# A change to a kernel

A Trainium2 kernel in raw Bass. Each change is traced through the code before it is run; then its result is given, and at the end why.

## The inputs

From the reference program:

~~~python
kernel_name = 'mk_recurrent_d1_jaxref_r4_e06a55'
~~~

The reference program's inputs, by name, type and shape:

~~~text
L0_attn_x: float32 [2, 2048, 256]
L0_attn_Wq: float32 [256, 256]
L0_attn_bq: float32 [256]
L0_attn_Wk: float32 [256, 256]
L0_attn_bk: float32 [256]
L0_attn_Wv: float32 [256, 256]
L0_attn_bv: float32 [256]
L0_attn_Wo: float32 [256, 256]
L0_attn_bo: float32 [256]
L0_attn_relative_k: float32 [511, 16]
L0_attn_relative_v: float32 [511, 16]
L0_ffn_in_proj_w: float32 [768, 256]
L0_ffn_in_proj_b: float32 [768]
L0_ffn_out_proj_w: float32 [256, 256]
L0_ffn_out_proj_b: float32 [256]
L0_ffn_ln1_g: float32 [256]
L0_ffn_ln1_b: float32 [256]
L0_ffn_ln2_g: float32 [256]
L0_ffn_ln2_b: float32 [256]
L0_ffn_wg: float32 [256, 8]
L0_ffn_w1: float32 [8, 256, 1024]
L0_ffn_b1: float32 [8, 1024]
L0_ffn_w2: float32 [8, 1024, 256]
L0_ffn_b2: float32 [8, 256]
~~~

## The kernel

This version passes the check below. Parts that the changes do not touch are left out, as marked.

~~~python
from contextlib import ExitStack
import concourse.bass as bass
from concourse import mybir
F32 = mybir.dt.float32
# ... lines 5 to 10 stand in the diff
AX_X = mybir.AxisListType.X
ds = bass.ds
P = 128
B, L, D = 2, 2048, 256
TOK = B * L
NT = TOK // P
H, DK = 16, 16
HH = H // 2
NC = B * 2
NI = L // P
W = HH * P
MAXLEN = 256
REL = 2 * MAXLEN - 1
EPS = 1e-5
FH, FHD = 4, 64
E, FF, CAP = 8, 1024, TOK // 8
# ... lines 27 to 34 stand in the diff
TSW = SPAN - 7
TVU = SPAN - P + 1
# ... lines 37 to 43 stand in the diff
START = 1
def start_counts(nc, sems):
    with nc.Block() as block:
        @block.sync
        def _(sp):
            for s in sems.values():
                sp.sem_inc(s, START)
def phase_project(nc, ins, dr, sem, sb, ps):
# ... lines 52 to 55 left out
    cst = sb("cst1", [P, C_N])
# ... lines 57 to 72 left out
    tp = ps("tp", [P, 2, CH * P])
# ... lines 74 to 77 left out
    S = {n: sem("a_" + n) for n in (
        "weights xload stats aggr eps std rstd normed kept tp_done xT proj qf p0 r1 p1 p2 hi lo cmm cf c0 cr1 c1 c2 vmm vout "
        "imm iout qstore0 qstore1 cstore vstore selc tabl tabl2").split()}
    start_counts(nc, S)
    with nc.Block() as block:
        @block.sync
        def _(sp):
# ... lines 85 to 90 left out
            for n, row in ((0, REL - 1), (1, 0)):
                src = bass.AP(ins["rk"].tensor, row * DK, [[1, DK], [0, HH], [1, 1]])
# ... lines 93 to 98 left out
            sp.dma_start(tk[:, mid + REL:SPAN],
                         bass.AP(rkT.tensor, REL - 1, [[REL, DK], [0, P], [1, 1]])).then_inc(S["tabl"], 16)
            tv, rv = dr["tv"], ins["rv"]
            sp.dma_start(tv[0:lo, :], bass.AP(rv.tensor, 0, [[0, lo], [1, DK]])).then_inc(S["tabl"], 16)
            sp.dma_start(tv[lo:mid, :], rv).then_inc(S["tabl"], 16)
            sp.dma_start(tv[mid:mid + REL, :], rv).then_inc(S["tabl"], 16)
            sp.dma_start(tv[mid + REL:SPAN, :],
                         bass.AP(rv.tensor, (REL - 1) * DK, [[0, P], [1, DK]])).then_inc(S["tabl"], 16)
            xv = ins["x"].rearrange("(c a p) n -> p c a n", a=CH, p=P)
            with sp.Fori(0, NCH // 2) as h:
                for u in range(2):
                    ch = h * 2 + u
                    sp.wait_ge(S["kept"], START + h * 2)
                    sp.dma_start(xc[:, u], xv[:, ds(ch, 1)].rearrange("p c a n -> p (c a) n")).then_inc(S["xload"], 16)
                    for n in range(4):
                        ready = ch * 4 + n + 1
# ... lines 115 to 122 stand in the diff
                                d = dr["qp"][ds(row, CH), q, :].rearrange("i (p l) -> p i l", l=P)
                                sp.dma_start(d, pair[:, n, q, :].rearrange("p (i l) -> p i l", l=P)).then_inc(S[f"qstore{n % 2}"], 16)
                            sp.wait_ge(S["c2"], START + ch * 2 + n + 1)
                            for q in range(PARTS):
                                for cl in range(2):
                                    d = dr["cs"][ds(row, CH), cl, q, :, :].rearrange("i h l -> h i l")
                                    sp.dma_start(d, cpart[cl * HH:(cl + 1) * HH, q, :].rearrange("h (i l) -> h i l", l=P)).then_inc(S["cstore"], 16)
                    sp.wait_ge(S["vout"], START + ch * CH + CH)
                    sp.dma_start(dr["v"].rearrange("(c a p) n -> p c a n", a=CH, p=P)[:, ds(ch, 1)].rearrange("p c a n -> p (c a) n"),
# ... lines 132 to 138 stand in the diff
        def _(dve):
            dve.wait_ge(S["weights"], START + 16 * 10)
            for n in range(2):
                nc.vector.tensor_scalar(selc[:, n, :], cst[:, C_HEAD:C_HEAD + HH], tc2[:, n:n + 1], None, ALU.mult).then_inc(S["selc"], 1)
            with dve.Fori(0, NCH // 2) as h:
                for u in range(2):
# ... lines 145 to 159 left out
                    for a in range(CH):
                        nc.vector.tensor_scalar(xnc[:, a, :], xc[:, u, a, :], mv[:, a, 0:1], rstd[:, a:a + 1],
                                                ALU.subtract, ALU.mult).then_inc(S["normed"], 1)
# ... lines 163 to 169 stand in the diff
                        else:
                            nc.vector.tensor_scalar(qf[:, n % 2, :], pq[:, n % 2, :], bqk[:, n:n + 1], DK ** -0.5,
                                                    ALU.add, ALU.mult).then_inc(S["qf"], 1)
                        dve.wait_ge(S["p0"], START + k + 1)
                        nc.vector.tensor_tensor(res[:], qf[:, n % 2, :], part[:, n % 2, 0, :], ALU.subtract).then_inc(S["r1"], 1)
                        if n < 2:
                            dve.wait_ge(S["hi"], START + ch * 2 + n + 1)
                            nc.vector.tensor_tensor(pair[:, n, 1, :], qf[:, n, :], pair[:, n, 0, :], ALU.subtract).then_inc(S["lo"], 1)
                        dve.wait_ge(S["p1"], START + k + 1)
                        nc.vector.tensor_tensor(part[:, n % 2, 2, :], res[:], part[:, n % 2, 1, :], ALU.subtract).then_inc(S["p2"], 1)
# ... lines 180 to 202 left out
        def _(act):
# ... lines 204 to 218 left out
        def _(pool):
# ... lines 220 to 223 left out
        def _(pe):
# ... lines 225 to 227 left out
            with pe.Fori(0, NCH) as ch:
                pe.wait_ge(S["normed"], START + ch * CH + CH)
                pe.wait_ge(S["xT"], START + ch * 2)
                for k in range(2):
                    for a in range(CH):
                        last = nc.tensor.transpose(tp[:, k, a * P:(a + 1) * P], xnc[:, a, k * P:(k + 1) * P], ident)
                last.then_inc(S["tp_done"], 1)
                pe.wait_ge(S["xT"], START + ch * 2 + 2)
                for n in range(4):
                    w, half = (wq, n) if n < 2 else (wk, n - 2)
                    pe.wait_ge(S["qf"], START + ch * 4 + (n - 1 if n > 1 else 0))
                    for k in range(2):
                        last = nc.tensor.matmul(pq[:, n % 2, :], w[:, k, half * P:(half + 1) * P], xT[:, k, :],
# ... lines 241 to 247 left out
                for a in range(CH):
                    pe.wait_ge(S["vout"], START + ch * CH + a)
                    for k in range(2):
                        last = nc.tensor.matmul(pv[:], xT[:, k, a * P:(a + 1) * P], wv[:, k, :], start=(k == 0), stop=(k == 1))
                    last.then_inc(S["vmm"], 1)
                    pe.wait_ge(S["iout"], START + ch * CH + a)
                    for c in range(2):
                        n = 512 if c == 0 else 256
                        for k in range(2):
                            last = nc.tensor.matmul(pi[:, c, 0:n], xT[:, k, a * P:(a + 1) * P], wi[:, k, c * 512:c * 512 + n],
                                                    start=(k == 0), stop=(k == 1))
                    last.then_inc(S["imm"], 1)
def phase_pairs(nc, ins, dr, sem, sb, ps):
# ... lines 261 to 263 left out
    cst = sb("cst2", [P, P])
# ... lines 265 to 269 left out
    pv_ = sb("pvp", [P, 2, 2, D])
# ... lines 271 to 278 left out
    tp = ps("tp2", [P, 2, 2, P])
# ... lines 280 to 282 left out
    S = {n: sem("b_" + n) for n in (
        "weights prod0 prod1 s0 s1 max diff exp sum rec prob vprod o tp oT proj z0 z1 stats aggr eps std rstd n0 n1 y1 kept "
        "ty y1T logit lout zset zeroed").split()}
# ... lines 286 to 325 left out
                    nc.vector.tensor_tensor(s[:, :, c, :], s[:, :, c, :], r[:], ALU.mult).then_inc(S["prob"], 1)
# ... lines 327 to 418 left out
    cst = sb("cst3", [P, C_N])
    mx, rec = sb("mx", [P, NT]), sb("rec", [P, NT])
# ... lines 421 to 423 left out
    loc, idx, keep, slot = sb("loc", [P, NT]), sb("idx", [P, NT]), sb("keep", [P, NT]), sb("slot", [P, NT])
# ... lines 425 to 495 left out
def phase_experts(nc, ins, dr, sem, sb, ps):
    CK = FF // P
    w1 = sb("w1e", [P, 2, CK, D])
    w2 = sb("w2e", [P, 2, CK, D])
    b1 = sb("b1e", [P, 2, CK])
    b2 = sb("b2e", [1, 2, D])
# ... lines 502 to 508 left out
    pw, pb, tp, py = ps("pw", [P, 2, 512]), ps("pb", [1, 512]), ps("tpe", [P, 2, CAP]), ps("pye", [P, 2, 512])
    S = {n: sem("d_" + n) for n in "load0 load1 const ones wmm bmm wout bout tp xT ymm yout stored".split()}
    with nc.Block() as block:
# ... lines 512 to 526 left out
        def _(pe):
            pe.wait_ge(S["const"], 16)
            pe.wait_ge(S["ones"], 1)
            for e in range(E):
# ... lines 531 to 543 left out
                for k in range(2):
                    for c in range(CK):
                        last = nc.tensor.matmul(pw[:, k, 0:D], w1[:, u, c, k * P:(k + 1) * P], w2[:, u, c, :],
# ... lines 547 to 559 left out
        def _(dve):
# ... lines 561 to 569 left out
        def _(act):
# ... lines 571 to 584 left out
def phase_gate(nc, ins, dr, sem, sb, ps):
    y1_all, gate, back_u = dr["y1_all"], dr["gate"], dr["back_u"]
    yg = sb("yg", [P, NT, D])
    g2, b2 = sb("g2", [P, D]), sb("b2ln", [P, D])
# ... lines 589 to 591 left out
    S = {n: sem("e_" + n) for n in "weights gathered z stats aggr eps std rstd n0 n1 n2 exp one rec out stored".split()}
    with nc.Block() as block:
        @block.sync
        def _(sp):
# ... lines 596 to 602 left out
        def _(pool):
# ... lines 604 to 607 left out
        def _(dve):
            dve.wait_ge(S["weights"], 32)
            dve.wait_ge(S["gathered"], 16 * NT)
            for h in range(NT // 4):
# ... lines 612 to 640 left out
                nc.vector.tensor_tensor(ez[:], z[:], ez[:], ALU.mult).then_inc(S["out"], 1)
        @block.scalar
        def _(act):
            for h in range(NT // 4):
# ... lines 645 to 647 left out
                if h:
                    act.wait_ge(S["stored"], 16 * h)
                nc.scalar.activation(ez[:], z[:], ACT.Exp, scale=-1.0).then_inc(S["exp"], 1)
def tile_at(i, k):
    if k >= 0:
        over = (i + k) // NI
        return (i + k) % NI, (2 * over if k < 3 else over + 1)
# ... lines 655 to 664 stand in the diff
    vrow = sb("vrow", [P, 4, HH * DK])
    vt = sb("vt", [P, 2, HH, 32])
# ... lines 667 to 672 stand in the diff
    cst = sb("cst6", [P, C_TRI])
    spp = ps("spp", [P, 2, 2, HH, 64])
# ... lines 675 to 703 stand in the diff
            for q in range(16):
# ... lines 705 to 760 stand in the diff
                                    start=True, stop=True)
        last.then_inc(S["mbp"], 1)
    def fold(pe, gg):
        pe.wait_ge(S["rom"], START + gg + 1)
        pe.wait_ge(S["pvs"], START + gg + 1)
        pe.wait_ge(S["normed"], START + gg)
        for h in range(HH):
            nc.tensor.matmul(otp[:, 0, :].rearrange("p (b l) -> p b l", b=16), cst[:, C_FOLD + 112 - 16 * h:C_FOLD + 240 - 16 * h],
                             rom[:, :, h, :], start=(h == 0), stop=False)
        for q in range(2):
            nc.tensor.matmul(otp[:, 0, :], cst[:, C_PICK + 64 - 64 * q:C_PICK + 192 - 64 * q], pvs[:, q, :],
                             start=False, stop=(q == 1))
        for q in range(2):
# ... lines 774 to 779 stand in the diff
        def _(sp):
            sp.dma_start(cst[:], ins["consts"][:, 0:C_TRI]).then_inc(S["tables"], 16)
# ... lines 782 to 997 stand in the diff
    x, g, y = sb("x6", [P, 2, CH, D]), sb("g6", [P, 2, CH, D]), sb("y6", [P, 2, CH, D])
    pp = ps("p6", [P, CH, 512])
    S = {n: sem("g_" + n) for n in "weights load0 load1 proj biased gated out store0 store1".split()}
    xv, gv, ov = (t.rearrange("(c a p) n -> p c a n", a=CH, p=P) for t in (ins["x"], dr["g"], ins["out"]))
    with nc.Block() as block:
        @block.sync
        def _(sp):
            sp.dma_start(wo[:], ins["woAT"].rearrange("(k p) n -> p k n", p=P)).then_inc(S["weights"], 16)
            sp.dma_start(bo[:], ins["boA"].partition_broadcast(P)).then_inc(S["weights"], 16)
            for ch in range(NCH):
# ... lines 1008 to 1017 left out
        def _(pe):
            pe.wait_ge(S["weights"], 32)
            for ch in range(NCH):
# ... lines 1021 to 1024 left out
                for a in range(CH):
                    for half in range(2):
                        last = nc.tensor.matmul(pp[:, a, 0:D], ot[:, u, half, a, :], wo[:, half, :], start=(half == 0), stop=(half == 1))
                last.then_inc(S["proj"], 1)
        @block.vector
        def _(dve):
# ... lines 1031 to 1042 left out
        def _(act):
            for ch in range(NCH):
                act.wait_ge(S["out"], ch + 1)
                act.dma_start(ov[:, ch], y[:, ch % 2]).then_inc(S[f"store{ch % 2}"], 16)
            for u in range(2):
                act.wait_ge(S[f"store{u}"], 16 * (NCH // 2))
def build(nc, ins):
    def dram(name, shape, dt=F32):
        return nc.dram_tensor(name, shape, dt, kind="Internal").ap()
    def scoped(ctx):
        def sb(name, shape, dt=F32):
            return ctx.enter_context(nc.sbuf_tensor(name, shape, dt))
        def ps(name, shape, dt=F32):
# ... lines 1056 to 1063 stand in the diff
        "tk": dram("key_table", [DK, SPAN]),
        "tv": dram("value_table", [SPAN, DK]),
        "disp": dram("dispatched", [TOK, D]),
        "yexp": dram("expert_rows", [TOK, D]),
        "g": dram("gate_rows", [TOK, D]),
        "ot": dram("attention_out", [NC * NI, P, P]),
    }
    with ExitStack() as whole:
        def sem(name):
            return whole.enter_context(nc.semaphore(name))
        with ExitStack() as gate_scope:
            sb, _ = scoped(gate_scope)
            dr["xn_all"] = dr["y1_all"] = sb("xn_all", [P, NT, D])
            dr["logits"] = sb("logits", [P, NT, E])
            dr["gate"] = sb("gate", [P, NT])
            dr["slot_u"], dr["back_u"] = sb("slot_u", [P, NT], U32), sb("back_u", [P, NT], U32)
            with ExitStack() as first:
                sb, _ = scoped(first)
# ... lines 1082 to 1092 left out
def kernel(**inputs):
# ... lines 1094 to 1099 left out
    def columns(b):
        return half_heads(b[None, :]).reshape(2, P).T
    consts = np.zeros((P, C_N), np.float32)
    p = np.arange(P)
    consts[p, C_ID + p] = 1
    consts[p, C_FOLD + 112 + p % 16] = 1
    for c in range(4):
        for d in range(DK):
            consts[32 * c + d, C_PICK + 64 + 16 * c + d] = 1
            consts[32 * c + DK, C_DEN + 64 + 16 * c + d] = 1
    consts[p, C_MASK + p // 16] = 1
    consts[p, C_MASKV + 7 - p // 16] = 1
    consts[:, C_TRI:C_TRI + P] = p[:, None] < p[None, :]
    consts[:, C_ONE:C_ONE + P] = 1
# ... lines 1114 to 1119 stand in the diff
        "wiT": a["L0_ffn_in_proj_w"].T, "woT": a["L0_ffn_out_proj_w"].T, "woAT": a["L0_attn_Wo"].T,
        "bqk": np.concatenate([columns(a["L0_attn_bq"]), columns(a["L0_attn_bk"])], 1),
        "bv": a["L0_attn_bv"], "bi": a["L0_ffn_in_proj_b"], "bo_f": a["L0_ffn_out_proj_b"], "boA": a["L0_attn_bo"],
        "rk": a["L0_attn_relative_k"], "rkT": a["L0_attn_relative_k"].T,
# ... lines 1124 to 1130 stand in the diff
    for name, v in host.items():
        arrays["in_" + name] = np.ascontiguousarray(v)
        ins[name] = nc.dram_tensor("in_" + name, v.shape, mybir.dt.from_np(v.dtype), kind="ExternalInput").ap()
    ins["out"] = nc.dram_tensor("out", (TOK, D), F32, kind="ExternalOutput").ap()
    build(nc, ins)
    r = run_bass_kernel_spmd(nc, [arrays], core_ids=[0])
    return r.results[0]["out"].reshape(B, L, D)
~~~

## The check

Each version is built for the chip and then run in the instruction-level simulator with its race detector on. The run must end, and the outputs must be finite and agree with the reference within bounds. A version can fail by a data race, a semaphore race, a deadlock, NaN or inf, wrong values, a read of memory that it has not written, or a refusal by the build. The simulator fills memory that was never written with NaN and refuses most reads of bytes that still belong to an earlier tile.

## Change 1, to the kernel above

~~~diff
--- before.py
+++ after.py
@@ -5,6 +5,7 @@
 BF16 = mybir.dt.bfloat16
 FP16 = mybir.dt.float16
 U32 = mybir.dt.uint32
+U16 = mybir.dt.uint16
 I32 = mybir.dt.int32
 ALU = mybir.AluOpType
 ACT = mybir.ActivationFunctionType
@@ -27,8 +28,12 @@
 CH = 4
 NCH = NT // CH
 BAND, HI, LO = 0, 1, 2
-KS = [0, 1, 2, -1, -2, -3, -4, -5, -6, 3, 4, 5, 6, 7, 8, 9]
-NB = 9
+USE = [0, 3, 1, 4, 2, 5, -1, 6, -2, 7, -3, 8, 9, -4, -5, -6]
+NX = 3
+LAST = USE[-NX:]
+SCORE = LAST + USE[:-NX]
+BANDS = [k for k in USE if k < 3]
+NB = len(BANDS)
 LOWEST = -6 * P - (P - 1)
 HIGHEST = 2 * P + (P - 1)
 SPAN = HIGHEST - LOWEST + 1
@@ -37,7 +42,9 @@
 TERMS = 6
 PARTS = 3
 QROWS = TERMS * DK
-ROWS = QROWS + PARTS
+ROWS = QROWS + 2 * PARTS
+K_PARTS = (0, 0, 0, 1, 1, 2)
+Q_PARTS = (0, 1, 2, 0, 1, 0)
 PAIRS = [(0, 0), (0, 1), (1, 0)]
 C_ID, C_FOLD, C_PICK, C_DEN, C_MASK, C_MASKV, C_TRI, C_ONE, C_HEAD, C_IOTA, C_CAPE = 0, 128, 368, 560, 752, 760, 768, 896, 1024, 1032, 1040
 C_N = 1048
@@ -115,8 +122,8 @@
                         sp.wait_ge(S["p2"], START + ready)
                         dst = dr["qs"] if n < 2 else dr["ks"]
                         row = (ch // 4) * (2 * NI) + (n % 2) * NI + (ch % 4) * CH
-                        for q in range(PARTS):
-                            d = dst[ds(row, CH), q * W * DK:(q + 1) * W * DK].rearrange("i (p l) -> p i l", l=P)
+                        for u6, q in enumerate(Q_PARTS if n < 2 else K_PARTS):
+                            d = dst[ds(row, CH), u6 * W * DK:(u6 + 1) * W * DK].rearrange("i (p l) -> p i l", l=P)
                             sp.dma_start(d, part[:, n % 2, q, :].rearrange("p (i l) -> p i l", l=P)).then_inc(S[f"qstore{n % 2}"], 16)
                         if n < 2:
                             for q in range(2):
@@ -132,7 +139,7 @@
                                  vs[:]).then_inc(S["vstore"], 16)
             sp.wait_ge(S["tabl"], START + 16 * 8)
             for n in range(2):
-                sp.wait_ge(S[f"qstore{n}"], START + 128 * NCH)
+                sp.wait_ge(S[f"qstore{n}"], START + 224 * NCH)
             sp.wait_ge(S["cstore"], START + 16 * 12 * NCH)
             sp.wait_ge(S["vstore"], START + 16 * NCH)
         @block.vector
@@ -163,7 +170,7 @@
                     for n in range(4):
                         k = ch * 4 + n
                         dve.wait_ge(S["proj"], START + k + 1)
-                        dve.wait_ge(S[f"qstore{n % 2}"], START + ch * 128 + (80 if n >= 2 else 0))
+                        dve.wait_ge(S[f"qstore{n % 2}"], START + ch * 224 + (128 if n >= 2 else 0))
                         dve.wait_ge(S["p2"], START + k)
                         if n < 2:
                             nc.vector.tensor_scalar(qf[:, n % 2, :], pq[:, n % 2, :], bqk[:, n:n + 1], None, ALU.add).then_inc(S["qf"], 1)
@@ -655,10 +662,10 @@
     inside = (i + k + NI) // NI
     return (i + k + NI) % NI, 1 - inside
 def phase_attend(nc, ins, dr, sem, sb, ps):
-    kst = sb("kst", [ROWS, NI, W], BF16)
-    slots = sb("slots", [P, NI, 2, HH, 64])
-    qst = sb("qst", [ROWS, 3, W], BF16)
-    qbd = sb("qbd", [P, 2, HH, P], FP16)
+    kt = sb("kt", [ROWS, 4, W], BF16)
+    slots = sb("slots", [P, NI + NX, 2, HH, 64])
+    qst = sb("qst", [ROWS, 2, W], BF16)
+    qbd = sb("qbd", [P, 2, 2, HH, P], FP16)
     tks = sb("tks", [P, 2, TSW], FP16)
     tvs = sb("tvs", [P, 2, TVU * DK], FP16)
     pp2 = sb("prob_parts", [P, 2, 2, 2, HH, 64], FP16)
@@ -667,6 +674,7 @@
     rc = sb("rc", [P, 3, DK])
     mx = sb("mxr", [P, 2, HH, 64])
     mb = sb("mb", [P, 2, HH, 64])
+    rom = sb("rom", [P, 16, HH, 8])
     mcol = sb("mcol", [P, 8])
     pvs = sb("pvs", [P, 2, P])
     otn = sb("otn", [P, P])
@@ -675,29 +683,36 @@
     ro = ps("ro", [P, 2, 8, HH, 8])
     pvp = ps("pvps", [P, 2, P])
     otp = ps("otp", [P, 2, P])
-    rom = mx[:].rearrange("p a h l -> p (a h l)").rearrange("p (b h l) -> p b h l", b=16, h=HH)
     mask = cst[:, C_MASK:C_MASK + 8]
     flat = slots[:].rearrange("p n a h l -> p (n a h l)")
     half_table = TVU * DK // 2
     tk_whole = flat[:, 0:TSW]
-    tv_whole = [flat[:, 2048:2048 + half_table]] * 2
+    tv_whole = flat[:, 2048:2048 + half_table]
+    NG = NC * NI
     S = {n: sem("f_" + n) for n in (
-        "tables preset kst q qbd_load qbd vrow0 vrow1 vrow2 vrow3 vt prob_hi prob_lo scored stored mxd turned mcol mbp mb sub prob used "
-        "split tables2 rom pvs folded rden normed otout").split()}
-    def scores(pe, gg, i, n, k, first):
-        if n == 0:
-            pe.wait_ge(S["q"], START + (gg + 1) * 16 * 4)
-            pe.wait_ge(S["qbd"], START + gg + 1)
-        if n < 2:
-            pe.wait_ge(S["mb"], START + gg)
+        "tables tables2 split preset k0 k1 k2 k3 q0 q1 qbd_load0 qbd_load1 qbd vrow0 vrow1 vrow2 vrow3 vt scored stored "
+        "mxd turned mcol mbp mb sub prob prob_hi prob_lo used rom pvs folded rden normed otout").split()}
+    def slot(g2, k):
+        if k in LAST:
+            return slots[:, LAST.index(k) * 2 + g2]
+        return slots[:, 2 * NX + USE.index(k)]
+    def used_before(gg, band):
+        return gg * NI + (USE.index(BANDS[band - 2]) + 1 if band >= 2 else 0)
+    def scores(pe, g, i, g2, m):
+        k = SCORE[m]
+        if m == 0:
+            pe.wait_ge(S[f"q{g2}"], START + (g // 2 + 1) * 48)
+            pe.wait_ge(S["qbd"], START + g + 1)
+        pe.wait_ge(S[f"k{m % 4}"], START + (g * 4 + m // 4 + 1) * 32)
+        if m < 2:
+            pe.wait_ge(S["mb"], START + g)
         else:
-            pe.wait_ge(S["stored"], START + gg * NI + n - 1)
-        j, cls = tile_at(i, k)
-        out = spp[:, n % 2]
+            pe.wait_ge(S["stored"], START + g * NI + m - 1)
+        out = spp[:, m % 2]
         def product(h):
             for half in range(2):
-                last = nc.tensor.matmul(out[:, half, h, :], kst[:, ds(j, 1), h * P:(h + 1) * P].rearrange("p a r -> p (a r)"),
-                                        qst[:, ds(cls, 1), h * P + half * 64:h * P + half * 64 + 64].rearrange("p a l -> p (a l)"),
+                last = nc.tensor.matmul(out[:, half, h, :], kt[:, m % 4, h * P:(h + 1) * P],
+                                        qst[:, g2, h * P + half * 64:h * P + half * 64 + 64],
                                         start=(h == 0), stop=(h == HH - 1), skip_group_check=True)
             return last
         def relative():
@@ -705,56 +720,52 @@
                 x0 = k * P - 8 * q - LOWEST - 7
                 for a, b in PAIRS:
                     nc.tensor.matmul(out[:, q // 8, :, (q % 8) * 8:(q % 8) * 8 + 8], tks[:, a, x0:x0 + P],
-                                     qbd[:, b, :, 8 * q:8 * q + 8], start=False, stop=False, skip_group_check=True)
+                                     qbd[:, g2, b, :, 8 * q:8 * q + 8], start=False, stop=False, skip_group_check=True)
         for h in range(HH - 1):
             product(h)
+        where_in_band(pe, i, k, relative)
+        product(HH - 1).then_inc(S["scored"], 1)
+    def where_in_band(pe, i, k, relative):
         if k == 0:
             relative()
-        elif -7 < k < 0:
-            with pe.If(i > -k - 1):
+        elif k in BANDS:
+            with pe.If(i > -k - 1 if k < 0 else i < NI - k):
                 relative()
-        elif k < 3:
-            with pe.If(i < NI - k):
-                relative()
-        product(HH - 1).then_inc(S["scored"], 1)
-    def values(pe, gg, i, n, k):
-        pe.wait_ge(S["prob"], START + gg * NI + n + 1)
-        pe.wait_ge(S["vt"], START + gg * NI + n + 1)
-        if n < NB:
-            pe.wait_ge(S["prob_lo"], START + gg * NB + n + 1)
-        if n == 0:
+    def values(pe, gg, i, g2, m):
+        k = USE[m]
+        pe.wait_ge(S["vt"], START + gg * NI + m + 1)
+        if k in BANDS:
+            pe.wait_ge(S["prob_lo"], START + gg * NB + BANDS.index(k) + 1)
+        else:
+            pe.wait_ge(S["prob"], START + gg * NI + m + 1)
+        if m == 0:
             pe.wait_ge(S["rom"], START + gg)
             pe.wait_ge(S["pvs"], START + gg)
         def relative():
+            parts = pp2[:, BANDS.index(k) % 2]
             for q in range(16):
                 u0 = k * P - 8 * q - 7 - LOWEST
                 for t, (a, b) in enumerate(PAIRS):
                     nc.tensor.matmul(ro[:, q // 8, q % 8, :, :], tvs[:, a, u0 * DK:(u0 + 8) * DK],
-                                     pp2[:, n % 2, b, q // 8, :, (q % 8) * 8:(q % 8) * 8 + 8],
-                                     start=(n == 0 and q % 8 == 0 and t == 0), stop=False, skip_group_check=True)
-        if k == 0:
-            relative()
-        elif -7 < k < 0:
-            with pe.If(i > -k - 1):
-                relative()
-        elif k < 3:
-            with pe.If(i < NI - k):
-                relative()
+                                     parts[:, b, q // 8, :, (q % 8) * 8:(q % 8) * 8 + 8],
+                                     start=(m == 0 and q % 8 == 0 and t == 0), stop=False, skip_group_check=True)
+        where_in_band(pe, i, k, relative)
         for h in range(HH):
             c, q = h % 4, h // 4
-            last = nc.tensor.matmul(pvp[32 * c:32 * c + 32, q, :].rearrange("p (a l) -> p a l", a=2), vt[:, n % 2, h, :],
-                                    slots[:, n, :, h, :], start=(n == 0 and q == 0), stop=(n == NI - 1),
+            last = nc.tensor.matmul(pvp[32 * c:32 * c + 32, q, :].rearrange("p (a l) -> p a l", a=2), vt[:, m % 2, h, :],
+                                    slot(g2, k)[:, :, h, :], start=(m == 0 and q == 0), stop=(m == NI - 1),
                                     skip_group_check=True)
         last.then_inc(S["used"], 1)
-    def turn_max(pe, gg):
-        pe.wait_ge(S["mxd"], START + (gg + 1) * NI)
-        pe.wait_ge(S["stored"], START + (gg + 1) * NI)
-        flat = mx[:].rearrange("p a h l -> p (a h l)")
+    def turn_max(pe, g):
+        pe.wait_ge(S["mxd"], START + (g + 1) * NI)
+        pe.wait_ge(S["stored"], START + (g + 1) * NI)
+        lanes = mx[:].rearrange("p a h l -> p (a h l)")
         tp = spp[:, 0].rearrange("p a h l -> p (a h l)")
         for c in range(8):
-            last = nc.tensor.transpose(tp[:, c * P:(c + 1) * P], flat[:, c * P:(c + 1) * P], cst[:, C_ID:C_ID + P])
+            last = nc.tensor.transpose(tp[:, c * P:(c + 1) * P], lanes[:, c * P:(c + 1) * P], cst[:, C_ID:C_ID + P])
         last.then_inc(S["turned"], 1)
-        pe.wait_ge(S["mcol"], START + gg + 1)
+    def spread_max(pe, g):
+        pe.wait_ge(S["mcol"], START + g + 1)
         bc = spp[:, 1].rearrange("p a h l -> p (a h l)")
         for c in range(8):
             last = nc.tensor.matmul(bc[:, c * P:(c + 1) * P], mcol[:, c:c + 1].to_broadcast([P, P]), cst[:, C_ID:C_ID + P],
@@ -774,6 +785,12 @@
             last = nc.tensor.matmul(otp[:, 1, :], cst[:, C_DEN + 64 - 64 * q:C_DEN + 192 - 64 * q], pvs[:, q, :],
                                     start=(q == 0), stop=(q == 1))
         last.then_inc(S["folded"], 1)
+    def over_groups(eng, body):
+        with eng.Fori(0, NG // 2 - 1) as t:
+            body(t * 2, 0, True)
+            body(t * 2 + 1, 1, True)
+        body(t * 0 + NG - 2, 0, True)
+        body(t * 0 + NG - 1, 1, False)
     start_counts(nc, S)
     with nc.Block() as block:
         @block.sync
@@ -782,216 +799,224 @@
             tk, tv = dr["tk"], dr["tv"]
             for l in range(8):
                 sp.dma_start(tk_whole[16 * l:16 * l + 16, :], tk[:, 7 - l:7 - l + TSW]).then_inc(S["tables"], 16)
-            sp.dma_start(tv_whole[0], bass.AP(tv.tensor, 0, [[DK, P], [1, TVU * DK // 2]])).then_inc(S["tables"], 16)
+            sp.dma_start(tv_whole, bass.AP(tv.tensor, 0, [[DK, P], [1, half_table]])).then_inc(S["tables"], 16)
             for n, row in ((1, REL - 1), (2, 0)):
-                src = bass.AP(ins["rv"].tensor, row * DK, [[0, P], [1, DK]])
-                sp.dma_start(rc[:, n, :], src).then_inc(S["tables"], 16)
+                sp.dma_start(rc[:, n, :], bass.AP(ins["rv"].tensor, row * DK, [[0, P], [1, DK]])).then_inc(S["tables"], 16)
             sp.wait_ge(S["split"], START + 4)
-            sp.dma_start(tv_whole[1], bass.AP(tv.tensor, TVU * DK // 2, [[DK, P], [1, TVU * DK // 2]])).then_inc(S["tables2"], 16)
-            def load_q(gg):
-                row = dr["qs"][ds(gg, 1), :]
-                at = 0
-                for parts in (3, 2, 1):
-                    rows = parts * DK
-                    src = row[:, 0:rows * W].rearrange("a (p n) -> p a n", n=W)
-                    sp.dma_start(qst[at:at + rows, :, :], src.to_broadcast([rows, 3, W])).then_inc(S["q"], 16)
-                    at += rows
-                sp.dma_start(qst[QROWS:ROWS, 1:3, :], dr["cs"][ds(gg, 1)].rearrange("a c q h l -> q (a c) (h l)")).then_inc(S["q"], 16)
+            sp.dma_start(tv_whole, bass.AP(tv.tensor, half_table, [[DK, P], [1, half_table]])).then_inc(S["tables2"], 16)
+            def load_q(g, g2):
+                row = dr["qs"][ds(g, 1), :].rearrange("a (p n) -> (a p) n", n=W)
+                sp.dma_start(qst[0:QROWS, g2, :], row).then_inc(S[f"q{g2}"], 16)
+                for cl in range(2):
+                    at = QROWS + cl * PARTS
+                    src = dr["cs"][ds(g, 1), cl].rearrange("a q h l -> (a q) (h l)")
+                    sp.dma_start(qst[at:at + PARTS, g2, :], src).then_inc(S[f"q{g2}"], 16)
                 for q in range(2):
-                    src = bass.AP(dr["qp"].tensor, (gg * 2 + q) * (DK * W), [[0, 8], [W, DK], [1, W]])
-                    sp.dma_start(qbd[:, q], src).then_inc(S["qbd_load"], 16)
-            def load_values(gg, i, c):
-                for n, k in enumerate(KS):
-                    j, _ = tile_at(i, k)
-                    if n < 4:
-                        sp.wait_ge(S["vt"], START + gg * NI)
-                    else:
-                        sp.wait_ge(S["vt"], START + gg * NI + n - 3)
-                    src = bass.AP(dr["v"].tensor, (c // 2) * (L * D) + (c % 2) * P + j * (P * D), [[D, P], [1, P]])
-                    sp.dma_start(vrow[:, n % 4, :], src).then_inc(S[f"vrow{n % 4}"], 16)
+                    src = bass.AP(dr["qp"].tensor, (g * 2 + q) * (DK * W), [[0, 8], [W, DK], [1, W]])
+                    sp.dma_start(qbd[:, g2, q], src).then_inc(S[f"qbd_load{g2}"], 16)
+            def load_key(g, i, m, scored):
+                j, cls = tile_at(i, SCORE[m])
+                if scored is not None:
+                    sp.wait_ge(S["scored"], scored)
+                row = dr["ks"][ds((g // NI) * NI + j, 1), :].rearrange("a (p n) -> (a p) n", n=W)
+                sp.dma_start(kt[0:QROWS, m % 4, :], row).then_inc(S[f"k{m % 4}"], 16)
+                src = ins["sel"][ds(cls, 1)].rearrange("a p n -> (a p) n")
+                sp.dma_start(kt[QROWS:ROWS, m % 4, :].bitcast(U16), src).then_inc(S[f"k{m % 4}"], 16)
+            def load_value(gg, i, m):
+                j, _ = tile_at(i, USE[m])
+                sp.wait_ge(S["vt"], START + gg * NI + max(m - 3, 0))
+                src = bass.AP(dr["v"].tensor, (gg // 32) * (L * D) + ((gg // NI) % 2) * P + j * (P * D), [[D, P], [1, P]])
+                sp.dma_start(vrow[:, m % 4, :], src).then_inc(S[f"vrow{m % 4}"], 16)
             def store(gg):
                 sp.wait_ge(S["normed"], START + gg + 1)
                 sp.dma_start(dr["ot"][ds(gg, 1)].rearrange("g p l -> p (g l)"), otn[:]).then_inc(S["otout"], 16)
-            with sp.Fori(0, NC) as c:
-                sp.wait_ge(S["scored"], START + c * (NI * NI))
-                sp.wait_ge(S["preset"], START + 4)
-                at = 0
-                for u, parts in enumerate((1, 1, 1, 2, 2, 3)):
-                    src = dr["ks"][ds(c * NI, NI), (parts - 1) * DK * W:parts * DK * W].rearrange("j (p n) -> p j n", n=W)
-                    sp.dma_start(kst[at:at + DK, :, :], src).then_inc(S["kst"], 16)
-                    at += DK
-                load_q(c * NI)
-                sp.wait_ge(S["scored"], START + c * (NI * NI) + NI)
-                load_q(c * NI + 1)
-                load_values(c * NI, c * 0, c)
-                with sp.Fori(1, NI - 1) as i:
-                    gg = c * NI + i
-                    sp.wait_ge(S["scored"], START + gg * NI + NI)
-                    load_q(gg + 1)
-                    store(gg - 1)
-                    load_values(gg, i, c)
-                store(c * NI + NI - 2)
-                load_values(c * NI + NI - 1, c * 0 + NI - 1, c)
-                store(c * NI + NI - 1)
-            sp.wait_ge(S["otout"], START + 16 * NC * NI)
+            load_q(0, 0)
+            for m in range(NI):
+                load_key(0, 0, m, START + m - 3 if m > 3 else None)
+            load_q(1, 1)
+            with sp.Fori(0, NG // 2 - 1) as t:
+                for u in range(2):
+                    gg = t * 2 + u
+                    sp.wait_ge(S["scored"], START + (gg + 1) * NI)
+                    for m in range(NI):
+                        load_value(gg, gg % NI, m)
+                        load_key(gg + 1, (gg + 1) % NI, m, START + (gg + 1) * NI + max(m - 3, 0))
+                        if m == 0:
+                            load_q(gg + 2, u)
+                    store(gg)
+            gg = t * 0 + NG - 2
+            for m in range(NI):
+                load_value(gg, gg % NI, m)
+                load_key(gg + 1, (gg + 1) % NI, m, START + (gg + 1) * NI + max(m - 3, 0))
+            store(gg)
+            for m in range(NI):
+                load_value(gg + 1, (gg + 1) % NI, m)
+            store(gg + 1)
+            sp.wait_ge(S["otout"], START + 16 * NG)
         @block.gpsimd
         def _(pool):
-            pool.wait_ge(S["preset"], START + 5)
+            pool.wait_ge(S["preset"], START + 3)
             pool.wait_ge(S["tables"], START + 16 * 12)
-            def diagonal(gg):
-                pool.wait_ge(S["qbd_load"], START + (gg + 1) * 32)
-                q = qbd[:].rearrange("p q h (b l) -> p (q h b) l", l=8)
+            def diagonal(g, g2):
+                pool.wait_ge(S[f"qbd_load{g2}"], START + (g // 2 + 1) * 32)
+                q = qbd[:, g2].rearrange("p q h (b l) -> p (q h b) l", l=8)
                 nc.gpsimd.tensor_tensor(q, q, mask.unsqueeze(1).to_broadcast([P, 2 * HH * 16, 8]), ALU.mult).then_inc(S["qbd"], 1)
-            def value_tiles(gg, i):
-                for n, k in enumerate(KS):
-                    j, cls = tile_at(i, k)
-                    pool.wait_ge(S["used"], START + gg * NI + (n - 1 if n else 0))
-                    pool.wait_ge(S[f"vrow{n % 4}"], START + (gg * 4 + n // 4 + 1) * 16)
-                    nc.gpsimd.tensor_tensor(vt[:, n % 2, :, 0:DK], vrow[:, n % 4, :].rearrange("p (h d) -> p h d", d=DK),
+            def body(gg, g2, more):
+                for m in range(NI):
+                    _, cls = tile_at(gg % NI, USE[m])
+                    pool.wait_ge(S[f"vrow{m % 4}"], START + (gg * 4 + m // 4 + 1) * 16)
+                    pool.wait_ge(S["used"], START + gg * NI + max(m - 1, 0))
+                    nc.gpsimd.tensor_tensor(vt[:, m % 2, :, 0:DK], vrow[:, m % 4, :].rearrange("p (h d) -> p h d", d=DK),
                                             rc[:, ds(cls, 1), :].to_broadcast([P, HH, DK]), ALU.add).then_inc(S["vt"], 1)
-            with pool.Fori(0, NC) as c:
-                diagonal(c * NI)
-                with pool.Fori(0, NI - 1) as i:
-                    diagonal(c * NI + i + 1)
-                    value_tiles(c * NI + i, i)
-                value_tiles(c * NI + NI - 1, NI - 1)
+                    if more and m == 7:
+                        diagonal(gg + 2, g2)
+            diagonal(0, 0)
+            diagonal(1, 1)
+            with pool.Fori(0, NG // 2 - 1) as t:
+                body(t * 2, 0, True)
+                body(t * 2 + 1, 1, True)
+            body(t * 0 + NG - 2, 0, False)
+            body(t * 0 + NG - 1, 1, False)
         @block.tensor
         def _(pe):
             pe.wait_ge(S["tables"], START + 16 * 12)
-            pe.wait_ge(S["preset"], START + 5)
+            pe.wait_ge(S["preset"], START + 3)
             pe.wait_ge(S["split"], START + 6)
-            with pe.Fori(0, NC) as c:
-                pe.wait_ge(S["kst"], START + c * 96 + 96)
-                for n, k in enumerate(KS):
-                    scores(pe, c * NI, c * 0, n, k, True)
-                turn_max(pe, c * NI)
-                with pe.Fori(0, NI - 1) as i:
-                    gg = c * NI + i
-                    for n, k in enumerate(KS):
-                        values(pe, gg, i, n, k)
-                        scores(pe, gg + 1, i + 1, n, k, False)
-                    turn_max(pe, gg + 1)
-                    fold(pe, gg)
-                for n, k in enumerate(KS):
-                    values(pe, c * NI + NI - 1, i * 0 + NI - 1, n, k)
-                fold(pe, c * NI + NI - 1)
+            def body(gg, g2, more):
+                i, g, j2 = gg % NI, gg + 1, 1 - g2
+                for m in range(NI - NX):
+                    values(pe, gg, i, g2, m)
+                    if more:
+                        scores(pe, g, g % NI, j2, m)
+                if more:
+                    for m in range(NI - NX, NI):
+                        scores(pe, g, g % NI, j2, m)
+                values(pe, gg, i, g2, NI - 3)
+                if more:
+                    turn_max(pe, g)
+                values(pe, gg, i, g2, NI - 2)
+                if more:
+                    spread_max(pe, g)
+                values(pe, gg, i, g2, NI - 1)
+                fold(pe, gg)
+            for m in range(NI):
+                scores(pe, 0, 0, 0, m)
+            turn_max(pe, 0)
+            spread_max(pe, 0)
+            over_groups(pe, body)
         @block.scalar
         def _(act):
-            def store_scores(gg, n, used):
-                act.wait_ge(S["scored"], START + gg * NI + n + 1)
+            def store_scores(g, g2, m, used):
+                act.wait_ge(S["scored"], START + g * NI + m + 1)
                 act.wait_ge(S["used"], START + used)
-                nc.scalar.activation(slots[:, n], spp[:, n % 2], ACT.Copy).then_inc(S["stored"], 1)
-            def exps(gg, n):
-                act.wait_ge(S["sub"], START + gg * NI + n + 1)
-                if n < NB:
-                    act.wait_ge(S["used"], START + gg * NI + max(n - 1, 0))
-                    nc.scalar.activation(pp2[:, n % 2, 0], slots[:, n], ACT.Exp).then_inc(S["prob_hi"], 1)
-                nc.scalar.activation(slots[:, n], slots[:, n], ACT.Exp).then_inc(S["prob"], 1)
-            def max_out(gg):
-                act.wait_ge(S["mbp"], START + gg + 1)
-                act.wait_ge(S["sub"], START + gg * NI)
+                nc.scalar.activation(slot(g2, SCORE[m]), spp[:, m % 2], ACT.Copy).then_inc(S["stored"], 1)
+            def exps(gg, g2, m):
+                k = USE[m]
+                act.wait_ge(S["sub"], START + gg * NI + m + 1)
+                if k in BANDS:
+                    band = BANDS.index(k)
+                    act.wait_ge(S["used"], START + used_before(gg, band))
+                    nc.scalar.activation(pp2[:, band % 2, 0], slot(g2, k), ACT.Exp).then_inc(S["prob_hi"], 1)
+                nc.scalar.activation(slot(g2, k), slot(g2, k), ACT.Exp).then_inc(S["prob"], 1)
+            def max_out(g):
+                act.wait_ge(S["mbp"], START + g + 1)
+                act.wait_ge(S["sub"], START + g * NI)
                 nc.scalar.activation(mb[:], spp[:, 1], ACT.Copy).then_inc(S["mb"], 1)
-            def values_out(gg):
+            def body(gg, g2, more):
+                exps(gg, g2, 0)
+                exps(gg, g2, 1)
+                for m in range(NI - NX):
+                    if more:
+                        k = SCORE[m]
+                        store_scores(gg + 1, 1 - g2, m, gg * NI + (0 if k in LAST else USE.index(k) + 1))
+                    exps(gg, g2, m + 2)
+                if more:
+                    for m in range(NI - NX, NI):
+                        store_scores(gg + 1, 1 - g2, m, gg * NI + USE.index(SCORE[m]) + 1)
+                exps(gg, g2, NI - 1)
+                if more:
+                    max_out(gg + 1)
                 act.wait_ge(S["used"], START + (gg + 1) * NI)
                 act.wait_ge(S["folded"], START + gg)
                 nc.scalar.activation(pvs[:], pvp[:], ACT.Copy).then_inc(S["pvs"], 1)
             act.wait_ge(S["split"], START + 6)
-            with act.Fori(0, NC) as c:
-                for n in range(NI):
-                    store_scores(c * NI, n, c * NI * NI)
-                max_out(c * NI)
-                with act.Fori(0, NI - 1) as i:
-                    gg = c * NI + i
-                    exps(gg, 0)
-                    exps(gg, 1)
-                    for n in range(NI):
-                        store_scores(gg + 1, n, gg * NI + n + 1)
-                        if n + 2 < NI:
-                            exps(gg, n + 2)
-                    max_out(gg + 1)
-                    values_out(gg)
-                for n in range(NI):
-                    exps(c * NI + NI - 1, n)
-                values_out(c * NI + NI - 1)
+            for m in range(NI):
+                store_scores(0, 0, m, 0)
+            max_out(0)
+            over_groups(act, body)
         @block.vector
         def _(dve):
-            def running_max(gg, n, folded=None):
-                dve.wait_ge(S["stored"], START + gg * NI + n + 1)
-                if n == 0:
-                    dve.wait_ge(S["folded"], START + folded)
-                    nc.vector.tensor_copy(mx[:], slots[:, 0]).then_inc(S["mxd"], 1)
+            def running_max(g, g2, m):
+                dve.wait_ge(S["stored"], START + g * NI + m + 1)
+                if m == 0:
+                    dve.wait_ge(S["turned"], START + g)
+                    nc.vector.tensor_copy(mx[:], slot(g2, SCORE[m])).then_inc(S["mxd"], 1)
                 else:
-                    dve.wait_ge(S["mxd"], START + gg * NI + n)
-                    nc.vector.tensor_tensor(mx[:], mx[:], slots[:, n], ALU.max).then_inc(S["mxd"], 1)
-            def subtract(gg, n):
-                if n == 0:
+                    dve.wait_ge(S["mxd"], START + g * NI + m)
+                    nc.vector.tensor_tensor(mx[:], mx[:], slot(g2, SCORE[m]), ALU.max).then_inc(S["mxd"], 1)
+            def subtract(gg, g2, m):
+                if m == 0:
                     dve.wait_ge(S["mb"], START + gg + 1)
-                nc.vector.tensor_tensor(slots[:, n], slots[:, n], mb[:], ALU.subtract).then_inc(S["sub"], 1)
-            def low_part(gg, n):
-                dve.wait_ge(S["prob"], START + gg * NI + n + 1)
-                dve.wait_ge(S["used"], START + gg * NI + max(n - 1, 0))
-                nc.vector.tensor_tensor(pp2[:, n % 2, 1], slots[:, n], pp2[:, n % 2, 0], ALU.subtract).then_inc(S["prob_lo"], 1)
-            def query_max(gg):
-                dve.wait_ge(S["turned"], START + gg + 1)
+                nc.vector.tensor_tensor(slot(g2, USE[m]), slot(g2, USE[m]), mb[:], ALU.subtract).then_inc(S["sub"], 1)
+            def low_part(gg, g2, m):
+                k = USE[m]
+                if k in BANDS:
+                    band = BANDS.index(k)
+                    dve.wait_ge(S["prob"], START + gg * NI + m + 1)
+                    dve.wait_ge(S["used"], START + used_before(gg, band))
+                    nc.vector.tensor_tensor(pp2[:, band % 2, 1], slot(g2, k), pp2[:, band % 2, 0],
+                                            ALU.subtract).then_inc(S["prob_lo"], 1)
+            def query_max(g):
+                dve.wait_ge(S["turned"], START + g + 1)
                 nc.vector.tensor_reduce(mcol[:], spp[:, 0].rearrange("p a h l -> p (a h l)").rearrange("p (c r) -> p c r", c=8),
                                         AX_X, ALU.max).then_inc(S["mcol"], 1)
-            def masked(gg):
+            def body(gg, g2, more):
+                g, j2 = gg + 1, 1 - g2
+                subtract(gg, g2, 0)
+                subtract(gg, g2, 1)
+                low_part(gg, g2, 0)
+                for m in range(NI - NX):
+                    subtract(gg, g2, m + 2)
+                    low_part(gg, g2, m + 1)
+                    if more:
+                        running_max(g, j2, m)
+                subtract(gg, g2, NI - 1)
+                if more:
+                    running_max(g, j2, NI - 3)
+                low_part(gg, g2, NI - 2)
+                if more:
+                    running_max(g, j2, NI - 2)
+                    running_max(g, j2, NI - 1)
+                    query_max(g)
+                low_part(gg, g2, NI - 1)
                 dve.wait_ge(S["used"], START + (gg + 1) * NI)
-                nc.vector.tensor_tensor(rom.rearrange("p b h l -> p (b h) l"), ro[:].rearrange("p a b h l -> p (a b h) l"),
-                                        mask_l.to_broadcast([P, P, 8]), ALU.mult).then_inc(S["rom"], 1)
-            def normalise(gg):
+                dve.wait_ge(S["folded"], START + gg)
+                nc.vector.tensor_tensor(rom[:].rearrange("p b h l -> p (b h) l"), ro[:].rearrange("p a b h l -> p (a b h) l"),
+                                        own.to_broadcast([P, P, 8]), ALU.mult).then_inc(S["rom"], 1)
                 dve.wait_ge(S["folded"], START + gg + 1)
                 dve.wait_ge(S["otout"], START + gg * 16)
                 nc.vector.reciprocal(otn[:], otp[:, 1, :]).then_inc(S["rden"], 1)
                 dve.wait_ge(S["rden"], START + gg + 1)
                 nc.vector.tensor_tensor(otn[:], otp[:, 0, :], otn[:], ALU.mult).then_inc(S["normed"], 1)
-            nc.vector.memset(kst[QROWS:ROWS, :, :], 1.0).then_inc(S["preset"], 1)
-            nc.vector.memset(qst[QROWS:ROWS, 0, :], 0.0).then_inc(S["preset"], 1)
             nc.vector.memset(rc[:, 0, :], 0.0).then_inc(S["preset"], 1)
             nc.vector.memset(vt[:], 0.0).then_inc(S["preset"], 1)
-            dve.wait_ge(S["preset"], START + 4)
+            dve.wait_ge(S["preset"], START + 2)
             nc.vector.memset(vt[:, :, :, DK:DK + 1], 1.0).then_inc(S["preset"], 1)
             dve.wait_ge(S["tables"], START + 16 * 12)
-            step = [START]
-            def split(dst, src):
-                for q, op in enumerate((None, ALU.subtract)):
-                    if op is None:
-                        ins_ = nc.vector.tensor_copy(dst[:, 0], src)
-                    else:
-                        ins_ = nc.vector.tensor_tensor(dst[:, 1], src, dst[:, 0], op)
-                    ins_.then_inc(S["split"], 1)
-                    step[0] += 1
-                    dve.wait_ge(S["split"], step[0])
-            split(tks[:], tk_whole)
-            split(tvs[:, :, 0:half_table], tv_whole[0])
-            dve.wait_ge(S["tables2"], START + 16)
-            split(tvs[:, :, half_table:], tv_whole[1])
-            mask_l = cst[:, C_MASKV:C_MASKV + 8].unsqueeze(1)
-            dve.wait_ge(S["tables"], START + 16 * 12)
-            with dve.Fori(0, NC) as c:
-                for n in range(NI):
-                    running_max(c * NI, n, c * NI)
-                query_max(c * NI)
-                with dve.Fori(0, NI - 1) as i:
-                    gg = c * NI + i
-                    subtract(gg, 0)
-                    subtract(gg, 1)
-                    low_part(gg, 0)
-                    for n in range(NI):
-                        if n + 2 < NI:
-                            subtract(gg, n + 2)
-                        if n + 1 < NB:
-                            low_part(gg, n + 1)
-                        running_max(gg + 1, n, gg)
-                    query_max(gg + 1)
-                    masked(gg)
-                    normalise(gg)
-                for n in range(NI):
-                    subtract(c * NI + NI - 1, n)
-                    if n < NB:
-                        low_part(c * NI + NI - 1, n)
-                masked(c * NI + NI - 1)
-                normalise(c * NI + NI - 1)
+            step = START
+            for dst, src in ((tks[:], tk_whole), (tvs[:, :, 0:half_table], tv_whole), (tvs[:, :, half_table:], tv_whole)):
+                if step == START + 4:
+                    dve.wait_ge(S["tables2"], START + 16)
+                nc.vector.tensor_copy(dst[:, 0], src).then_inc(S["split"], 1)
+                dve.wait_ge(S["split"], step + 1)
+                nc.vector.tensor_tensor(dst[:, 1], src, dst[:, 0], ALU.subtract).then_inc(S["split"], 1)
+                step += 2
+                dve.wait_ge(S["split"], step)
+            own = cst[:, C_MASKV:C_MASKV + 8].unsqueeze(1)
+            for m in range(NI):
+                running_max(0, 0, m)
+            query_max(0)
+            over_groups(dve, body)
 def phase_out(nc, ins, dr, sem, sb, ps):
     wo, bo = sb("woA", [P, 2, D]), sb("boA", [P, D])
     ot = sb("ot", [P, 2, 2, CH, P])
@@ -1056,8 +1081,8 @@
             return ctx.enter_context(nc.psum_tensor(name, shape, dt))
         return sb, ps
     dr = {
-        "qs": dram("q_parts", [NC * NI, PARTS * DK * W], BF16),
-        "ks": dram("k_parts", [NC * NI, PARTS * DK * W], BF16),
+        "qs": dram("q_parts", [NC * NI, TERMS * DK * W], BF16),
+        "ks": dram("k_parts", [NC * NI, TERMS * DK * W], BF16),
         "qp": dram("q_pair", [NC * NI, 2, DK * W], FP16),
         "cs": dram("class_constants", [NC * NI, 2, PARTS, HH, P], BF16),
         "v": dram("v_rows", [TOK, D]),
@@ -1114,6 +1139,8 @@
     consts[p, C_HEAD + p % HH] = 1
     consts[:, C_IOTA:C_IOTA + E] = E - np.arange(E)
     consts[:, C_CAPE:C_CAPE + E] = CAP * np.arange(E)
+    sel = np.zeros((3, 2 * PARTS, W), np.uint16)
+    sel[HI, :PARTS] = sel[LO, PARTS:] = 0x3F80
     host = {
         "x": a["L0_attn_x"].reshape(TOK, D),
         "wqT": half_heads(a["L0_attn_Wq"].T), "wkT": half_heads(a["L0_attn_Wk"].T), "wvT": a["L0_attn_Wv"].T,
@@ -1124,7 +1151,7 @@
         "rv": a["L0_attn_relative_v"],
         "g1": a["L0_ffn_ln1_g"], "b1ln": a["L0_ffn_ln1_b"], "g2": a["L0_ffn_ln2_g"], "b2ln": a["L0_ffn_ln2_b"],
         "wg": a["L0_ffn_wg"], "w1T": a["L0_ffn_w1"].transpose(0, 2, 1), "w2": a["L0_ffn_w2"],
-        "b1e": a["L0_ffn_b1"].reshape(E, FF // P, P).transpose(0, 2, 1), "b2e": a["L0_ffn_b2"], "consts": consts,
+        "b1e": a["L0_ffn_b1"].reshape(E, FF // P, P).transpose(0, 2, 1), "b2e": a["L0_ffn_b2"], "consts": consts, "sel": sel,
     }
     nc = bacc.Bacc("TRN2", target_bir_lowering=False, num_devices=1)
     arrays, ins = {}, {}
~~~

### Trace

1. Hunks in order.
 - Adds `U16`.
 - `USE`/`LAST`/`SCORE`/`BANDS` replace `KS`. `ROWS` becomes 102, with new tables `K_PARTS` and `Q_PARTS`.
 - Phase a stores six copies of q and k parts per row. The `qstore` counts move from 128/80 to 224/128.
 - Phase f buffers: `kst` becomes a 4-deep `kt`, `slots` has 19 entries, `qst` and `qbd` are double, and `rom` is its own tensor.
 - Phase f semaphores: `k0..3`, `q0/1` and `qbd_load0/1` are new; `kst` is gone.
 - Every engine body runs over 64 flat groups through `over_groups`. PE delays the last three values and splits `turn_max`/`spread_max`.
 - DRAM `qs`/`ks` widen, and the host adds `sel`.

2. `qstore` counts. For n=0 there are 6 part stores plus 2 pair stores, 8*16=128. For n=2 there are 6, which is 96. The sum is 224 per chunk on each parity. The DVE waits `ch*224` and `ch*224+128`, and the tail waits `224*NCH`. All agree. `part` is rewritten only after `qf`, which follows the wait. Some lines of ACT in this phase are left out.

3. Are the six terms paired as before? Old `kst` took parts (1,1,1,2,2,3), that is 0,0,0,1,1,2, equal to `K_PARTS`. Old `qst` took 3, 2, 1 parts, that is 0,1,2,0,1,0, equal to `Q_PARTS`. For the class rows, `sel[HI,:3]` and `sel[LO,3:]` are 0x3F80, bf16 1.0, and BAND is zero. `qst` rows 96..98 hold `cs` class 0 and rows 99..101 hold class 1, which the old code placed at classes 1 and 2. Same sum, and all 102 rows are written by DMA.

4. Space. `kt` is 8192 B against 32768, `qst` 4096 against 6144, `qbd` 8192 against 4096, `slots` 77824 against 65536, `rom` +4096. Net is -6144 B per partition. PSUM tensors are unchanged.

5. Slot indices. `LAST`=[-4,-5,-6] takes 0..5 by parity; the rest take 6..18. The staged tables cover floats 0..1271 and 2048..11263 of `flat`. ACT writes slots only after `split` START+6, and the second tv load waits `split` START+4, after its first reader. The DVE's loop reaches step START+4 at the third pair and there waits `tables2`. Ordered.

6. Key loads. Slot m%4 for m=4 of group 0 waits `scored` START+1, so score 0 is finished. Later groups wait `(gg+1)*16+max(m-3,0)`; at m=0..3 the whole previous group is scored. PE waits `(g*4+m//4+1)*32`, two DMAs of 16 each. No later load of that semaphore starts before its PE reader has passed, so other increments cannot fill the count. The last is group 63: 8192+START.

7. Query loads. `load_q(gg+2,u)` follows `scored` (gg+1)*16, so both `qst` and `qbd` of that parity are read out. `q` is 3*16=48 per load and `qbd_load` is 32; both waits use g//2+1. `diagonal` runs for 0, 1, then gg+2 up to 63, and `qbd` counts in that order. `load_q(1,1)` comes behind `scored` START+12, which needs only group 0's query. No cycle.

8. Are scores overwriting live probabilities? For SCORE[3]=0 the store waits `used` gg*16+1, and for SCORE[15]=9 it waits gg*16+13. PE has done values 0..12 before scores 13..15, so this is met. For LAST the other parity's slot was last used by group gg-1, covered by `used` gg*16. Closed.

9. `pp2`. Bands sit at USE positions 0,2,4,6,8,10,13,14,15. Band 8 (m=15) waits `used` gg*16+14, meaning values(13). PE runs values(13) before `turn_max`, so ACT's `exps(15)` proceeds. `prob_lo` counts go in BANDS order. Dropping the `prob` wait for bands is covered, since `low_part` waited for `prob`.

10. Can the tail of a body deadlock? DVE: subtract 15, running_max 13, low 14, running_max 14 and 15, query_max, low 15. ACT stores 13..15, then exps 15, then `max_out`. PE: scores 13..15, values 13, turn (needs `mxd` 16), values 14 (needs low 14, earlier), spread (needs `mcol`), values 15 (needs low 15, after query_max, which needs the turn already issued). SP's load_value(15) waits vt +12, whose pool tiles need `used` of at most 10. It all advances.

11. Reused accumulators. Scores m<2 of g wait `mb` START+g, which implies `mbp` and `mcol`, so both halves of `spp` are free. `turn_max` waits all stores. `mx` is restarted after `turned` START+g. `rom` is written after `folded` START+gg and `used` (gg+1)*16; `ro` restarts after `rom`; `pvp` after `pvs`. USE[0]=0 is unconditional, so the start flags of `ro` are always issued.

12. Group coverage. Fori over 31 gives 0..61, then 62 with more and 63 without. SP's tail loads keys for 63 only, then values for 63. PE's last body does all 16 values. vt waits: preset is 3 memsets, tables 12 DMAs.

13. Address forms. `cs[ds(g,1), cl]` merges a size-1 axis with a mismatched stride; a merge of that kind, `"p a r -> p (a r)"` over `kst`, already built. v's offset uses gg//32 and (gg//16)%2, equal to c//2 and c%2. `bitcast(U16)` matches `sel`'s dtype and width.

14. Does the prologue build? `scores(pe, 0, 0, 0, m)` makes `i > -k - 1` a plain Python bool, so `pe.If(False)` or `pe.If(True)` is called, where the old code passed `c * 0`. Nothing printed settles whether If takes a bool; the Trainium skill does not say. The tail keeps `t * 0 + NG - 2`, a form like the former `i * 0`. This stays open as a build risk.

15. Weighing. Counts, slots and the PE/ACT/DVE orders close on every trip. The riskiest new access is the score store into a slot shared with the previous group, closed by `gg * NI + ... USE.index(k) + 1` on `used`. The only open item is the bool in `pe.If`. A pass is the forecast, with build refusal next.

Verdict before the run: it passes the check (chance of passing: 72 in 100).

### Result

The version passed the check.

## Why change 1 passed

A near version failed with a data race:

~~~text
RaceCondition: Single-core race (core 0)
WRITE(slots) without proper synchronization with prior op READ(slots) which is DVE instruction #1120, but this WRITE is only synchronized with DVE instructions through #1117.
Prior Instruction I-11411 : DVE TensorTensor wait:S[f_mxd]>=3 out=[dt.float32@mxr_set:[[1024, 128], [1, 1024]]] in=[dt.float32@mxr_set:[[1024, 128], [1, 1024]], dt.float32@slots_set+4096:[[19456, 128], [1, 1024]]] op=AluOpType.max  update:S[f_mxd]++1
[cut]
~~~

From that version to this one:

~~~diff
--- before.py
+++ after.py
@@ -696,5 +696,5 @@
         if k in LAST:
             return slots[:, LAST.index(k) * 2 + g2]
-        return slots[:, NX + USE.index(k)]
+        return slots[:, 2 * NX + USE.index(k)]
     def used_before(gg, band):
         return gg * NI + (USE.index(BANDS[band - 2]) + 1 if band >= 2 else 0)
~~~

The easiest place to break is the new numbering of `slots`. Scores are stored in `SCORE` order and consumed in `USE` order, and only the three `LAST` tiles are doubled by parity. `LAST.index(k) * 2 + g2` uses entries 0 to 5, so the thirteen shared tiles must start at 6. `return slots[:, 2 * NX + USE.index(k)]` gives them 6 to 18, exactly the 19 entries of `NI + NX`.

The near version used `NX + USE.index(k)`, entries 3 to 15, which overlap 3 to 5. Its message names the reader: a max with wait `f_mxd>=3`, hence m = 2 of group 0, at `slots_set+4096`. With 1024 elements per entry that is entry 4, the tile `SCORE[2]` = -6, g2 = 0. The writer is cut; likely it is ACT's `store_scores(0, 0, 4, 0)`, since `SCORE[4]` = 3 gave 3 + 1 = 4. That store waits on `scored` and `used`, neither of which says that DVE has read entry 4. Here the same store goes to entry 7.

The rule comes from the message: a write must be ordered after every earlier read of its bytes by another engine. Shared entries are reused only by the next group, and `USE.index(k) + 1` on `used` orders that reuse.

The trace in hindsight. The forecast was right. Step 5 decided it: `LAST` takes 0..5, "the rest take 6..18", so no two live tiles share an entry; step 8 adds the reuse by the next group. Step 1 is false in "Every engine body runs over 64 flat groups through `over_groups`": only PE, ACT and DVE call it, while Pool and SP write their own loops. The pass settles the doubt of step 14, since the build took the plain bool in `pe.If`, and the merged `cs` view of step 13. Step 2 noted that some ACT lines of the first phase are left out. Nothing was run on a chip.

To carry over. When a buffer gains a doubled part beside a shared part, list the entries each index formula yields for every key and parity, and check that they are disjoint: waits written for reuse by the next group do not order two tiles of one group.
